# A change to a kernel

A Trainium2 kernel in Tile. Each change is traced through the code before it is run; then its result is given, and at the end why.

## The inputs

From the reference program:

~~~python
kernel_name = 'mk_seq_preln_d1_jaxref_r8_549cf1'
_drawn_inputs = setup_inputs
def setup_inputs(seed: int=0):
    np.random.seed(seed)
    _w = jnp.asarray
    def _L0_attn_setup():
        import jax, jax.numpy as jnp
        import numpy as np
        EPS = 1e-05
        HEADS = 16
        DIM_HEAD = 64
        SCALE = DIM_HEAD ** (-0.5)
        def _layernorm(x, g, b):
            mu = jnp.mean(x, axis=-1, keepdims=True)
            var = jnp.var(x, axis=-1, keepdims=True)
            return (x - mu) * jax.lax.rsqrt(var + EPS) * g + b
        key = jax.random.key(seed)
        ks = jax.random.split(key, 4)
        b, n, dim = (2, 256, 128)
        inner = HEADS * DIM_HEAD
        x = jax.random.normal(ks[0], (b, n, dim), dtype=jnp.float32)
        Wq = jax.random.normal(ks[1], (dim, inner), dtype=jnp.float32) * dim ** (-0.5)
        Wkv = jax.random.normal(ks[2], (dim, 2 * DIM_HEAD), dtype=jnp.float32) * dim ** (-0.5)
        Wo = jax.random.normal(ks[3], (inner, dim), dtype=jnp.float32) * inner ** (-0.5)
        return {'x': x, 'ln1_g': jnp.ones((dim,), jnp.float32), 'ln1_b': jnp.zeros((dim,), jnp.float32), 'Wq': Wq, 'Wkv': Wkv, 'Wo': Wo, 'ln2_g': jnp.ones((dim,), jnp.float32), 'ln2_b': jnp.zeros((dim,), jnp.float32)}
    _L0_attn_in = _L0_attn_setup()
    def _L0_ffn_setup():
        import jax, jax.numpy as jnp
        import numpy as np
        H = 128
        F = 512
        E = 8
        TOP_K = 2
        B, S = (1, 256)
        key = jax.random.key(seed)
        k0, k1, k2, k3 = jax.random.split(key, 4)
        hidden_states = jax.random.normal(k0, (B, S, H), dtype=jnp.float32)
        gate_w = jax.random.normal(k1, (E, H), dtype=jnp.float32) * 0.02
        gate_up_w = jax.random.normal(k2, (E, 2 * F, H), dtype=jnp.float32) * 0.02
        down_w = jax.random.normal(k3, (E, H, F), dtype=jnp.float32) * 0.02
        return {'hidden_states': hidden_states, 'gate_w': gate_w, 'gate_up_w': gate_up_w, 'down_w': down_w}
    _L0_ffn_in = _L0_ffn_setup()
    _d = {'L0_attn_x': _L0_attn_in['x'], 'L0_attn_ln1_g': _L0_attn_in['ln1_g'], 'L0_attn_ln1_b': _L0_attn_in['ln1_b'], 'L0_attn_Wq': _L0_attn_in['Wq'], 'L0_attn_Wkv': _L0_attn_in['Wkv'], 'L0_attn_Wo': _L0_attn_in['Wo'], 'L0_attn_ln2_g': _L0_attn_in['ln2_g'], 'L0_attn_ln2_b': _L0_attn_in['ln2_b'], 'L0_ffn_gate_w': _L0_ffn_in['gate_w'], 'L0_ffn_gate_up_w': _L0_ffn_in['gate_up_w'], 'L0_ffn_down_w': _L0_ffn_in['down_w']}
    _x0 = _d['L0_attn_x']
    _d['L0_attn_x'] = jax.random.normal(jax.random.fold_in(jax.random.key(seed), 1), (4, 512, 128), dtype=_x0.dtype)
    del _x0
    return _d
def setup_inputs(seed=0):
    import zlib
    import numpy as np
    out = dict(_drawn_inputs(seed))
    spreads = {'L0_attn_ln1_g': (1.0, 0.2),
     'L0_attn_ln1_b': (0.0, 0.1),
     'L0_attn_ln2_g': (1.0, 0.2),
     'L0_attn_ln2_b': (0.0, 0.1)}
    factors = {'L0_ffn_gate_w': 8.0, 'L0_ffn_gate_up_w': 8.0, 'L0_ffn_down_w': 8.0}
    for name, (base, spread) in spreads.items():
        noise = np.random.default_rng([zlib.crc32(name.encode()), seed]).standard_normal(out[name].shape)
        drawn = base * np.exp(spread * noise) if base else spread * noise
        out[name] = jnp.asarray(drawn.astype(out[name].dtype))
    for name, factor in factors.items():
        out[name] = (out[name] * factor).astype(out[name].dtype)
    return out
~~~

## The kernel

This version passes the check below.

~~~python
from contextlib import ExitStack
import concourse.bass as bass
import concourse.tile as tile
from concourse import mybir
from concourse.masks import make_identity
from concourse._compat import with_exitstack
F32 = mybir.dt.float32
AF = mybir.ActivationFunctionType
ALU = mybir.AluOpType
AX = mybir.AxisListType
EPS = 1e-05
HEADS = 16
DH = 64
SCALE = DH ** (-0.5)
@with_exitstack
def tile_attention_then_moe(
    ctx: ExitStack,
    tc: tile.TileContext,
    x: bass.AP,
    g1: bass.AP,
    b1: bass.AP,
    wq: bass.AP,
    wkv: bass.AP,
    wo: bass.AP,
    g2: bass.AP,
    b2: bass.AP,
    gate_t: bass.AP,
    gu_t: bass.AP,
    down_t: bass.AP,
    out: bass.AP,
):
    nc = tc.nc
    P = 128
    B, S, D = x.shape
    NT = S // P
    NP = HEADS // 2
    E, F2 = gu_t.shape[1:]
    F = F2 // 2
    NF = F // P
    const = ctx.enter_context(tc.tile_pool(name="const", bufs=1))
    p2 = ctx.enter_context(tc.tile_pool(name="p2", bufs=2))
    p1 = ctx.enter_context(tc.tile_pool(name="p1", bufs=1))
    p4 = ctx.enter_context(tc.tile_pool(name="p4", bufs=4))
    p3 = ctx.enter_context(tc.tile_pool(name="p3", bufs=3))
    small = ctx.enter_context(tc.tile_pool(name="small", bufs=4))
    ps_sc = ctx.enter_context(tc.tile_pool(name="ps_sc", bufs=2, space=bass.MemoryType.PSUM))
    ps_tp = ctx.enter_context(tc.tile_pool(name="ps_tp", bufs=3, space=bass.MemoryType.PSUM))
    ps_av = ctx.enter_context(tc.tile_pool(name="ps_av", bufs=1, space=bass.MemoryType.PSUM))
    xs = []
    for b in range(B):
        xb = const.tile([P, NT, D], F32, tag=f"x{b}", name=f"x{b}")
        nc.sync.dma_start(xb, x[b].rearrange("(c p) d -> p c d", p=P))
        xs.append(xb)
    g1_sb = const.tile([P, 1], F32, tag="g1", name="g1_sb")
    b1_sb = const.tile([P, 1], F32, tag="b1", name="b1_sb")
    nc.scalar.dma_start(g1_sb, g1.rearrange("(p o) -> p o", o=1))
    nc.scalar.dma_start(b1_sb, b1.rearrange("(p o) -> p o", o=1))
    wkk = const.tile([P, 2, DH], F32, tag="wkk", name="wkk")
    wv = const.tile([P, DH], F32, tag="wv", name="wv")
    for j in range(2):
        nc.scalar.dma_start(wkk[:, j, :], wkv[:, 0:DH])
    nc.scalar.dma_start(wv, wkv[:, DH : 2 * DH])
    wq_sb = const.tile([P, NP, P], F32, tag="wq", name="wq_sb")
    nc.scalar.dma_start(wq_sb, wq.rearrange("d (c i) -> d c i", i=P))
    wo_sb = const.tile([P, NP, D], F32, tag="wo", name="wo_sb")
    nc.sync.dma_start(wo_sb, wo.rearrange("(c p) d -> p c d", p=P))
    g2_sb = const.tile([P, D], F32, tag="g2", name="g2_sb")
    b2_sb = const.tile([P, D], F32, tag="b2", name="b2_sb")
    nc.sync.dma_start(g2_sb, g2.partition_broadcast(P))
    nc.sync.dma_start(b2_sb, b2.partition_broadcast(P))
    gate_sb = const.tile([P, E], F32, tag="gate", name="gate_sb")
    nc.sync.dma_start(gate_sb, gate_t)
    gu_sb, down_sb = [], []
    for e in range(E):
        w = const.tile([P, F2], F32, tag=f"gu{e}", name=f"gu{e}")
        nc.sync.dma_start(w, gu_t[:, e, :])
        gu_sb.append(w)
        w = const.tile([P, NF, D], F32, tag=f"down{e}", name=f"down{e}")
        nc.sync.dma_start(w, down_t[:, e])
        down_sb.append(w)
    ident = const.tile([P, P], F32, tag="ident", name="ident")
    make_identity(nc, ident)
    neg_half = const.tile([P, NT], F32, tag="neg_half", name="neg_half")
    nc.gpsimd.memset(neg_half, -0.5)
    rank = const.tile([P, NT, E], F32, tag="rank", name="rank")
    for e in range(E):
        nc.gpsimd.memset(rank[:, :, e : e + 1], float(E - e))
    def normalize(dst, src, tag):
        st = small.tile([P, NT, 6], F32, tag="st", name=f"st_{tag}")
        mv = small.tile([P, NT, 2], F32, tag="mv", name=f"mv_{tag}")
        for c in range(NT):
            nc.vector.bn_stats(st[:, c, :], src[:, c, :])
        for c in range(NT):
            nc.vector.bn_aggr(mv[:, c, :], st[:, c, :])
        ve = small.tile([P, NT], F32, tag="ve", name=f"ve_{tag}")
        nc.vector.tensor_scalar_add(ve, mv[:, :, 1], EPS)
        rstd = small.tile([P, NT], F32, tag="rstd", name=f"rstd_{tag}")
        nc.gpsimd.tensor_tensor(rstd, ve, neg_half, ALU.pow)
        for c in range(NT):
            nc.vector.tensor_scalar(
                dst[:, c, :], src[:, c, :], mv[:, c, 0:1], rstd[:, c : c + 1],
                ALU.subtract, ALU.mult,
            )
    def project(b):
        y = p2.tile([P, NT, D], F32, tag="ln", name=f"y_{b}")
        normalize(y, xs[b], f"a{b}")
        xn = p2.tile([P, NT, D], F32, tag="ln", name=f"xn_{b}")
        normalize(xn, y, f"b{b}")
        tp = ps_tp.tile([P, NT, P], F32, tag="tp", name=f"tp_x_{b}")
        for c in range(NT):
            nc.tensor.transpose(tp[:, c, :], xn[:, c, :], ident)
        xnT = p2.tile([P, NT, P], F32, tag="xnT", name=f"xnT_{b}")
        nc.vector.tensor_scalar(xnT, tp, g1_sb, b1_sb, ALU.mult, ALU.add)
        xnT_flat = xnT.rearrange("p c t -> p (c t)")
        kp = ps_tp.tile([P, S], F32, tag="tp", name=f"kp_{b}")
        nc.tensor.matmul(kp, wkk.rearrange("p j d -> p (j d)"), xnT_flat, start=True, stop=True)
        kT = p2.tile([P, S], F32, tag="kT", name=f"kT_{b}")
        nc.scalar.copy(kT, kp)
        vp = ps_tp.tile([P, NT, DH], F32, tag="tp", name=f"vp_{b}")
        for c in range(NT):
            nc.tensor.matmul(vp[:, c, :], xnT[:, c, :], wv, start=True, stop=True)
        v = p2.tile([P, NT, DH], F32, tag="v", name=f"v_{b}")
        nc.vector.tensor_copy(v, vp)
        qT = p2.tile([P, NP, S], F32, tag="qT", name=f"qT_{b}")
        for c in range(0, NP, 2):
            qp = ps_sc.tile([P, 2, S], F32, tag="sc", name=f"qp_{b}_{c}")
            for j in range(2):
                nc.tensor.matmul(qp[:, j, :], wq_sb[:, c + j, :], xnT_flat, start=True, stop=True)
            if c % 4 == 0:
                nc.scalar.mul(qT[:, c : c + 2, :], qp, SCALE)
            else:
                nc.vector.tensor_scalar_mul(qT[:, c : c + 2, :], qp, SCALE)
        return qT, kT, v
    def attend(b, p, qT, kT, v, oT):
        exT = p2.tile([P, 2, NT, S], F32, tag="exT", name=f"exT_{b}_{p}")
        for t in range(NT):
            sc = ps_sc.tile([P, 2, S], F32, tag="sc", name=f"sc_{b}_{p}_{t}")
            for j in range(2):
                half = slice(j * DH, (j + 1) * DH)
                nc.tensor.matmul(
                    sc[:, j, :], qT[half, p, t * P : (t + 1) * P], kT[half, :],
                    start=True, stop=True,
                )
            nmax = small.tile([P, 2], F32, tag="nmax", name=f"nmax_{b}_{p}_{t}")
            nc.vector.tensor_reduce(nmax, sc, AX.X, ALU.max, negate=True)
            ex = p4.tile([P, 2, S], F32, tag="ex", name=f"ex_{b}_{p}_{t}")
            den = small.tile([P, 2], F32, tag="den", name=f"den_{b}_{p}_{t}")
            for j in range(2):
                nc.scalar.activation(
                    ex[:, j, :], sc[:, j, :], AF.Exp, bias=nmax[:, j : j + 1],
                    accum_out=den[:, j : j + 1],
                )
            rden = small.tile([P, 2], F32, tag="rden", name=f"rden_{b}_{p}_{t}")
            nc.vector.reciprocal(rden, den)
            for j in range(2):
                nc.gpsimd.tensor_scalar_mul(ex[:, j, :], ex[:, j, :], rden[:, j : j + 1])
            for j in range(2):
                tp = ps_tp.tile([P, NT, P], F32, tag="tp", name=f"tp_{b}_{p}_{t}_{j}")
                for c in range(NT):
                    nc.tensor.transpose(tp[:, c, :], ex[:, j, c * P : (c + 1) * P], ident)
                at = exT[:, j, :, t * P : (t + 1) * P]
                if j == 0 and t % 2 == 0:
                    nc.scalar.copy(at, tp)
                else:
                    nc.vector.tensor_copy(at, tp)
        av = ps_av.tile([P, S], F32, tag="av", name=f"av_{b}_{p}")
        for c in range(NT):
            for j in range(2):
                nc.tensor.matmul(
                    av[j * DH : (j + 1) * DH, :], v[:, c, :], exT[:, j, c, :],
                    start=(c == 0), stop=(c == NT - 1),
                )
        nc.scalar.copy(oT[:, p, :], av)
    def output(b, oT, y):
        for t in range(NT):
            yp = ps_tp.tile([P, D], F32, tag="tp", name=f"yp_{b}_{t}")
            for c in range(NP):
                last = nc.tensor.matmul(
                    yp, oT[:, c, t * P : (t + 1) * P], wo_sb[:, c, :],
                    start=(c == 0), stop=(c == NP - 1),
                )
            nc.scalar.copy(y[:, t, :], yp)
        return last
    def between(b, y):
        yn = p2.tile([P, NT, D], F32, tag="ln", name=f"yn_{b}")
        normalize(yn, y, f"c{b}")
        nc.gpsimd.tensor_tensor(yn, yn, g2_sb.unsqueeze(1).to_broadcast([P, NT, D]), ALU.mult)
        nc.gpsimd.tensor_tensor(yn, yn, b2_sb.unsqueeze(1).to_broadcast([P, NT, D]), ALU.add)
        nc.gpsimd.tensor_tensor(xs[b], xs[b], yn, ALU.add)
        hn = p2.tile([P, NT, D], F32, tag="ln", name=f"hn_{b}")
        normalize(hn, xs[b], f"d{b}")
        tp = ps_tp.tile([P, NT, P], F32, tag="tp", name=f"tp_h_{b}")
        for c in range(NT):
            nc.tensor.transpose(tp[:, c, :], hn[:, c, :], ident)
        hT = const.tile([P, NT, P], F32, tag=f"hT{b}", name=f"hT_{b}")
        nc.vector.tensor_copy(hT, tp)
        return hT
    def route(b, hT):
        def t1(what):
            return small.tile([P, NT], F32, tag=what, name=f"{what}_{b}")
        def t8(what):
            return small.tile([P, NT, E], F32, tag=what, name=f"{what}_{b}")
        def wide(a):
            return a.unsqueeze(2).to_broadcast([P, NT, E])
        def first_largest(a, what):
            m, eq, r, hit = t1("m_" + what), t8("eq_" + what), t1("r_" + what), t8("hit_" + what)
            nc.vector.tensor_reduce(m, a, AX.X, ALU.max)
            nc.vector.tensor_tensor(eq, a, wide(m), ALU.is_equal)
            nc.vector.tensor_tensor(eq, eq, rank, ALU.mult)
            nc.vector.tensor_reduce(r, eq, AX.X, ALU.max)
            nc.vector.tensor_tensor(hit, eq, wide(r), ALU.is_equal)
            return hit
        lp = ps_tp.tile([P, NT, E], F32, tag="tp", name=f"lp_{b}")
        for c in range(NT):
            nc.tensor.matmul(lp[:, c, :], hT[:, c, :], gate_sb, start=True, stop=True)
        lmax, lg, pr, ssum, rsum = t1("lmax"), t8("lg"), t8("pr"), t1("ssum"), t1("rsum")
        nc.vector.tensor_reduce(lmax, lp, AX.X, ALU.max)
        nc.vector.tensor_tensor(lg, lp, wide(lmax), ALU.subtract)
        nc.scalar.activation(pr, lg, AF.Exp)
        nc.vector.tensor_reduce(ssum, pr, AX.X, ALU.add)
        nc.vector.reciprocal(rsum, ssum)
        nc.vector.tensor_tensor(pr, pr, wide(rsum), ALU.mult)
        hit1 = first_largest(pr, "a")
        rest = t8("rest")
        nc.vector.scalar_tensor_tensor(rest, hit1, -2.0, pr, ALU.mult, ALU.add)
        hit2 = first_largest(rest, "b")
        top, tsum, trec = t8("top"), t1("tsum"), t1("trec")
        nc.vector.tensor_tensor(top, hit1, hit2, ALU.add)
        nc.vector.tensor_tensor(top, top, pr, ALU.mult)
        nc.vector.tensor_reduce(tsum, top, AX.X, ALU.add)
        nc.vector.reciprocal(trec, tsum)
        comb = const.tile([P, NT, E], F32, tag=f"comb{b}", name=f"comb_{b}")
        nc.vector.tensor_tensor(comb, top, wide(trec), ALU.mult)
        return comb
    def experts(b, hT, comb):
        hT_flat = hT.rearrange("p c t -> p (c t)")
        for e in range(E):
            act = p2.tile([P, NF, S], F32, tag="exT", name=f"act_{b}_{e}")
            for f in range(NF):
                gu = ps_sc.tile([P, 2, S], F32, tag="sc", name=f"gu_{b}_{e}_{f}")
                for j in range(2):
                    at = j * F + f * P
                    nc.tensor.matmul(
                        gu[:, j, :], gu_sb[e][:, at : at + P], hT_flat, start=True, stop=True
                    )
                ge = p3.tile([P, S], F32, tag="ge", name=f"ge_{b}_{e}_{f}")
                nc.scalar.activation(ge, gu[:, 0, :], AF.Gelu)
                nc.vector.tensor_tensor(act[:, f, :], ge, gu[:, 1, :], ALU.mult)
            dn = ps_tp.tile([P, NT, D], F32, tag="tp", name=f"dn_{b}_{e}")
            for c in range(NT):
                for f in range(NF):
                    nc.tensor.matmul(
                        dn[:, c, :], act[:, f, c * P : (c + 1) * P], down_sb[e][:, f, :],
                        start=(f == 0), stop=(f == NF - 1),
                    )
            for c in range(NT):
                nc.vector.scalar_tensor_tensor(
                    xs[b][:, c, :], dn[:, c, :], comb[:, c, e : e + 1], xs[b][:, c, :],
                    ALU.mult, ALU.add,
                )
        nc.sync.dma_start(out[b].rearrange("(c p) d -> p c d", p=P), xs[b])
    hTs, combs, last = [], [], None
    qkv = project(0)
    for b in range(B):
        y = p2.tile([P, NT, D], F32, tag="y", name=f"y_at_{b}")
        oT = p1.tile([P, NP, S], F32, tag="oT", name=f"oT_{b}")
        for p in range(NP):
            attend(b, p, *qkv, oT)
            if p == NP // 2 and b + 1 < B:
                ahead = project(b + 1)
        last = output(b, oT, y)
        if b + 1 < B:
            qkv = ahead
        hTs.append(between(b, y))
        combs.append(route(b, hTs[b]))
    with tc.issue_after(last.ins):
        for b in range(B):
            experts(b, hTs[b], combs[b])
_OUT = ((4, 512, 128), "float32")
def kernel(**inputs):
    import numpy as _np
    import concourse.bacc as _bacc
    import concourse.tile as _tile
    from concourse import mybir as _mybir
    from concourse.bass_utils import run_bass_kernel_spmd as _run
    def given(name):
        return _np.asarray(inputs["L0_" + name])
    gate_up, down = given("ffn_gate_up_w"), given("ffn_down_w")
    E, D, F = down.shape
    laid = {
        "x": given("attn_x"),
        "ln1_g": given("attn_ln1_g"),
        "ln1_b": given("attn_ln1_b"),
        "wq": given("attn_Wq"),
        "wkv": given("attn_Wkv"),
        "wo": given("attn_Wo"),
        "ln2_g": given("attn_ln2_g"),
        "ln2_b": given("attn_ln2_b"),
        "gate_t": given("ffn_gate_w").T,
        "gate_up_t": gate_up.transpose(2, 0, 1),
        "down_t": down.transpose(0, 2, 1).reshape(E, F // 128, 128, D).transpose(2, 0, 1, 3),
    }
    nc = _bacc.Bacc("TRN2", target_bir_lowering=False, num_devices=1)
    arrays, args = {}, []
    for name, a in laid.items():
        a = _np.ascontiguousarray(a)
        arrays[f"in_{name}_dram"] = a
        args.append(nc.dram_tensor(f"in_{name}_dram", a.shape, _mybir.dt.from_np(a.dtype), kind="ExternalInput").ap())
    args.append(nc.dram_tensor("out_0_dram", _OUT[0], _mybir.dt.from_np(_np.dtype(_OUT[1])), kind="ExternalOutput").ap())
    with _tile.TileContext(nc) as tc:
        tile_attention_then_moe(tc, *args)
    r = _run(nc, [arrays], core_ids=[0])
    return r.results[0]["out_0_dram"]
~~~

## The check

Each version is built for the chip and then run in the instruction-level simulator with its race detector on. The run must end, and the outputs must be finite and agree with the reference within bounds. A version can fail by a data race, a semaphore race, a deadlock, NaN or inf, wrong values, a read of memory that it has not written, or a refusal by the build. The simulator fills memory that was never written with NaN and refuses most reads of bytes that still belong to an earlier tile. Tile gives a tile its slot at its first write; tiles of one tag take their slots in the order in which the code first writes them, while other ready work may be reordered; a deadlock over slots is found when the kernel is built.

## Change 1, to the kernel above

~~~diff
--- before.py
+++ after.py
@@ -12,6 +12,7 @@
 HEADS = 16
 DH = 64
 SCALE = DH ** (-0.5)
+TURN = 3
 @with_exitstack
 def tile_attention_then_moe(
     ctx: ExitStack,
@@ -40,7 +41,7 @@
     const = ctx.enter_context(tc.tile_pool(name="const", bufs=1))
     p2 = ctx.enter_context(tc.tile_pool(name="p2", bufs=2))
     p1 = ctx.enter_context(tc.tile_pool(name="p1", bufs=1))
-    p4 = ctx.enter_context(tc.tile_pool(name="p4", bufs=4))
+    p5 = ctx.enter_context(tc.tile_pool(name="p5", bufs=5))
     p3 = ctx.enter_context(tc.tile_pool(name="p3", bufs=3))
     small = ctx.enter_context(tc.tile_pool(name="small", bufs=4))
     ps_sc = ctx.enter_context(tc.tile_pool(name="ps_sc", bufs=2, space=bass.MemoryType.PSUM))
@@ -104,65 +105,76 @@
     def project(b):
         y = p2.tile([P, NT, D], F32, tag="ln", name=f"y_{b}")
         normalize(y, xs[b], f"a{b}")
+        yield
         xn = p2.tile([P, NT, D], F32, tag="ln", name=f"xn_{b}")
         normalize(xn, y, f"b{b}")
+        yield
         tp = ps_tp.tile([P, NT, P], F32, tag="tp", name=f"tp_x_{b}")
         for c in range(NT):
             nc.tensor.transpose(tp[:, c, :], xn[:, c, :], ident)
         xnT = p2.tile([P, NT, P], F32, tag="xnT", name=f"xnT_{b}")
         nc.vector.tensor_scalar(xnT, tp, g1_sb, b1_sb, ALU.mult, ALU.add)
         xnT_flat = xnT.rearrange("p c t -> p (c t)")
+        yield
         kp = ps_tp.tile([P, S], F32, tag="tp", name=f"kp_{b}")
         nc.tensor.matmul(kp, wkk.rearrange("p j d -> p (j d)"), xnT_flat, start=True, stop=True)
         kT = p2.tile([P, S], F32, tag="kT", name=f"kT_{b}")
         nc.scalar.copy(kT, kp)
+        yield
         vp = ps_tp.tile([P, NT, DH], F32, tag="tp", name=f"vp_{b}")
         for c in range(NT):
             nc.tensor.matmul(vp[:, c, :], xnT[:, c, :], wv, start=True, stop=True)
         v = p2.tile([P, NT, DH], F32, tag="v", name=f"v_{b}")
         nc.vector.tensor_copy(v, vp)
+        yield
         qT = p2.tile([P, NP, S], F32, tag="qT", name=f"qT_{b}")
-        for c in range(0, NP, 2):
-            qp = ps_sc.tile([P, 2, S], F32, tag="sc", name=f"qp_{b}_{c}")
-            for j in range(2):
-                nc.tensor.matmul(qp[:, j, :], wq_sb[:, c + j, :], xnT_flat, start=True, stop=True)
-            if c % 4 == 0:
-                nc.scalar.mul(qT[:, c : c + 2, :], qp, SCALE)
+        for c in range(NP):
+            qp = ps_tp.tile([P, S], F32, tag="tp", name=f"qp_{b}_{c}")
+            nc.tensor.matmul(qp, wq_sb[:, c, :], xnT_flat, start=True, stop=True)
+            if c % 2 == 0:
+                nc.scalar.mul(qT[:, c, :], qp, SCALE)
             else:
-                nc.vector.tensor_scalar_mul(qT[:, c : c + 2, :], qp, SCALE)
-        return qT, kT, v
-    def attend(b, p, qT, kT, v, oT):
-        exT = p2.tile([P, 2, NT, S], F32, tag="exT", name=f"exT_{b}_{p}")
-        for t in range(NT):
-            sc = ps_sc.tile([P, 2, S], F32, tag="sc", name=f"sc_{b}_{p}_{t}")
-            for j in range(2):
-                half = slice(j * DH, (j + 1) * DH)
-                nc.tensor.matmul(
-                    sc[:, j, :], qT[half, p, t * P : (t + 1) * P], kT[half, :],
-                    start=True, stop=True,
-                )
-            nmax = small.tile([P, 2], F32, tag="nmax", name=f"nmax_{b}_{p}_{t}")
-            nc.vector.tensor_reduce(nmax, sc, AX.X, ALU.max, negate=True)
-            ex = p4.tile([P, 2, S], F32, tag="ex", name=f"ex_{b}_{p}_{t}")
-            den = small.tile([P, 2], F32, tag="den", name=f"den_{b}_{p}_{t}")
-            for j in range(2):
-                nc.scalar.activation(
-                    ex[:, j, :], sc[:, j, :], AF.Exp, bias=nmax[:, j : j + 1],
-                    accum_out=den[:, j : j + 1],
-                )
-            rden = small.tile([P, 2], F32, tag="rden", name=f"rden_{b}_{p}_{t}")
-            nc.vector.reciprocal(rden, den)
-            for j in range(2):
-                nc.gpsimd.tensor_scalar_mul(ex[:, j, :], ex[:, j, :], rden[:, j : j + 1])
-            for j in range(2):
-                tp = ps_tp.tile([P, NT, P], F32, tag="tp", name=f"tp_{b}_{p}_{t}_{j}")
-                for c in range(NT):
-                    nc.tensor.transpose(tp[:, c, :], ex[:, j, c * P : (c + 1) * P], ident)
-                at = exT[:, j, :, t * P : (t + 1) * P]
-                if j == 0 and t % 2 == 0:
-                    nc.scalar.copy(at, tp)
-                else:
-                    nc.vector.tensor_copy(at, tp)
+                nc.vector.tensor_scalar_mul(qT[:, c, :], qp, SCALE)
+            if c == NP - 1:
+                qkv[b] = qT, kT, v
+            yield
+    def scores(b, p, t):
+        qT, kT, _ = qkv[b]
+        sc = ps_sc.tile([P, 2, S], F32, tag="sc", name=f"sc_{b}_{p}_{t}")
+        for j in range(2):
+            half = slice(j * DH, (j + 1) * DH)
+            nc.tensor.matmul(
+                sc[:, j, :], qT[half, p, t * P : (t + 1) * P], kT[half, :], start=True, stop=True
+            )
+        return sc
+    def weigh(b, p, t, sc):
+        nmax = small.tile([P, 2], F32, tag="nmax", bufs=6, name=f"nmax_{b}_{p}_{t}")
+        nc.vector.tensor_reduce(nmax, sc, AX.X, ALU.max, negate=True)
+        ex = p5.tile([P, 2, S], F32, tag="ex", name=f"ex_{b}_{p}_{t}")
+        den = small.tile([P, 2], F32, tag="den", bufs=6, name=f"den_{b}_{p}_{t}")
+        for j in range(2):
+            nc.scalar.activation(
+                ex[:, j, :], sc[:, j, :], AF.Exp, bias=nmax[:, j : j + 1],
+                accum_out=den[:, j : j + 1],
+            )
+        return ex, den
+    def divide(b, p, t, ex, den):
+        rden = small.tile([P, 2], F32, tag="rden", bufs=6, name=f"rden_{b}_{p}_{t}")
+        nc.vector.reciprocal(rden, den)
+        for j in range(2):
+            nc.gpsimd.tensor_scalar_mul(ex[:, j, :], ex[:, j, :], rden[:, j : j + 1])
+    def turn(b, p, t, ex, exT):
+        for j in range(2):
+            tp = ps_tp.tile([P, NT, P], F32, tag="tp", name=f"tp_{b}_{p}_{t}_{j}")
+            for c in range(NT):
+                nc.tensor.transpose(tp[:, c, :], ex[:, j, c * P : (c + 1) * P], ident)
+            at = exT[:, j, :, t * P : (t + 1) * P]
+            if j == 0:
+                nc.scalar.copy(at, tp)
+            else:
+                nc.vector.tensor_copy(at, tp)
+    def values(b, p, exT, oT):
+        v = qkv[b][2]
         av = ps_av.tile([P, S], F32, tag="av", name=f"av_{b}_{p}")
         for c in range(NT):
             for j in range(2):
@@ -170,17 +182,61 @@
                     av[j * DH : (j + 1) * DH, :], v[:, c, :], exT[:, j, c, :],
                     start=(c == 0), stop=(c == NT - 1),
                 )
-        nc.scalar.copy(oT[:, p, :], av)
-    def output(b, oT, y):
+            if c == NT - 1:
+                nc.scalar.copy(oT[:, p, :], av)
+            yield
+    def output(b, oT):
+        y = p2.tile([P, NT, D], F32, tag="y", name=f"y_at_{b}")
         for t in range(NT):
             yp = ps_tp.tile([P, D], F32, tag="tp", name=f"yp_{b}_{t}")
             for c in range(NP):
-                last = nc.tensor.matmul(
+                last[0] = nc.tensor.matmul(
                     yp, oT[:, c, t * P : (t + 1) * P], wo_sb[:, c, :],
                     start=(c == 0), stop=(c == NP - 1),
                 )
             nc.scalar.copy(y[:, t, :], yp)
-        return last
+            yield
+        hTs.append(between(b, y))
+        yield
+        combs.append(route(b, hTs[b]))
+        yield
+    def advance(rows):
+        while rows:
+            if next(rows[0], rows) is not rows:
+                return
+            rows.pop(0)
+    def attention():
+        steps = [(b, p, t) for b in range(B) for p in range(NP) for t in range(NT)]
+        per = NP * NT
+        held, exTs, oTs, rows, others = {}, {}, {}, [], []
+        for _ in project(0):
+            pass
+        for i in range(len(steps) + TURN + NT + 1):
+            if i < len(steps):
+                held[i] = [scores(*steps[i])]
+            if 0 <= i - TURN < len(steps):
+                b, p, t = steps[i - TURN]
+                if t == 0:
+                    exTs[b, p] = p2.tile([P, 2, NT, S], F32, tag="exT", name=f"exT_{b}_{p}")
+                turn(b, p, t, held.pop(i - TURN)[0], exTs[b, p])
+            advance(rows)
+            if 0 <= i - TURN < len(steps) and t == NT - 1:
+                if p == 0:
+                    oTs[b] = p1.tile([P, NP, S], F32, tag="oT", name=f"oT_{b}")
+                rows.append(values(b, p, exTs.pop((b, p)), oTs[b]))
+            if 0 <= i - 1 < len(steps):
+                divide(*steps[i - 1], *held[i - 1])
+            if i < len(steps):
+                held[i] = weigh(*steps[i], *held[i])
+            done = i - TURN - NT
+            if done >= 0 and done % per == per - 1:
+                others.insert(0, output(done // per, oTs[done // per]))
+            if i < len(steps) and i % per == per // 2 - 2 and i // per + 1 < B:
+                others.append(project(i // per + 1))
+            advance(others)
+        for piece in others:
+            for _ in piece:
+                pass
     def between(b, y):
         yn = p2.tile([P, NT, D], F32, tag="ln", name=f"yn_{b}")
         normalize(yn, y, f"c{b}")
@@ -259,21 +315,10 @@
                     ALU.mult, ALU.add,
                 )
         nc.sync.dma_start(out[b].rearrange("(c p) d -> p c d", p=P), xs[b])
-    hTs, combs, last = [], [], None
-    qkv = project(0)
-    for b in range(B):
-        y = p2.tile([P, NT, D], F32, tag="y", name=f"y_at_{b}")
-        oT = p1.tile([P, NP, S], F32, tag="oT", name=f"oT_{b}")
-        for p in range(NP):
-            attend(b, p, *qkv, oT)
-            if p == NP // 2 and b + 1 < B:
-                ahead = project(b + 1)
-        last = output(b, oT, y)
-        if b + 1 < B:
-            qkv = ahead
-        hTs.append(between(b, y))
-        combs.append(route(b, hTs[b]))
-    with tc.issue_after(last.ins):
+    hTs, combs, qkv, last = [], [], {}, [None]
+    with tc.manual_schedule():
+        attention()
+    with tc.issue_after(last[0].ins):
         for b in range(B):
             experts(b, hTs[b], combs[b])
 _OUT = ((4, 512, 128), "float32")
~~~

### Trace

1. Hunks in order.
   - `TURN = 3` is new.
   - Pool `p4` (4 bufs) becomes `p5` (5 bufs) for tag `ex`, 4096 bytes a slot.
   - `project` becomes a generator; `qp` moves from `ps_sc` to `ps_tp` tag `tp` as `[P, S]`, and `qkv[b]` is set at `c == NP - 1`.
   - `attend` splits into `scores`, `weigh`, `divide`, `turn` and the generator `values`; `nmax`, `den` and `rden` get `bufs=6`.
   - `output` becomes a generator that also runs `between` and `route`, with `last[0]`.
   - `advance` and `attention` are new.
   - The main body runs `attention()` under `tc.manual_schedule()`.

2. Space. The old total must be near the limit, so it is added up in bytes per partition, small tiles padded to 32.
   - const: xs 8192, g1 and b1 64, wkk 512, wv 256, wq 4096, wo 4096, g2 and b2 1024, gate 32, gu 32768, down 16384, ident 512, neg_half 32, rank 128, hT 8192, comb 512. Sum 76800.
   - p2: ln 4096, xnT 4096, kT 4096, v 2048, qT 32768, exT 32768, y 4096. Sum 83968.
   - p1 16384; p5 5 × 4096 = 20480; p3 6144.
   - small: st, mv, ve, rstd 192 × 4 = 768; nmax, den, rden 96 × 6 = 576; route's nine narrow and eight wide tags (288 + 1024) × 4 = 5248. Sum 6592.
   - Total 210368. The Trainium skill's SBUF page gives 224 KiB less 16 KiB, so about 208 KiB; about 2,500 bytes remain. It fits, narrowly.

3. PSUM. `sc` is `[P, 2, 512]` fp32, two banks, times 2 bufs: 4 banks. `tp` has 3 and `av` has 1. The sum is 8 of 8. The new `qp` is `[128, 512]` fp32, 2 KiB, exactly one bank, so its matmul stays in a bank.

4. `held` by hand.
   - i=0: `held[0] = [sc]`; no turn; `0 <= i - TURN` is false, so the unset `t` is not read; no divide; `held[0] = (ex, den)`.
   - i=1: `divide(*steps[0], *held[0])` receives ex and den.
   - i=3: `held.pop(0)[0]` is ex of step 0, divided at i=1.
   - i=130: pops 127, which was divided at i=128.
   
   Does a turn ever get `sc` instead of ex? Entry i is replaced in iteration i, three iterations earlier. No.

5. Slots of the score path. `weigh(i)` first writes `ex` i after `turn(i-3)` has been issued, so at most three ex tiles are live of 5. `sc` i is read only by `weigh(i)`; two slots are enough. `den` lives from i to i+1, of 6. `nmax` and `rden` are used within a single iteration.

6. `values` and `exT`. With q = p + 8b, `exT` q is first written at i=4q+3 and its last turn is at 4q+6. The row is appended at 4q+6 after `advance(rows)`, so c=0..3 run at 4q+7..4q+10. At 4q+11 the generator ends, `rows.pop(0)` follows, and the next row (appended at 4q+10) starts in the same call. No drift builds up. `exT` q+2 is first written at 4q+11, one iteration after the last read of q. Two slots suffice in issue order.
   Could c=0 precede the last turn? The append comes after `turn(...)` with `t == NT - 1`, so all four token blocks exist.

7. `av`, one bank. The group is now open over four iterations, with score, transpose and projection matmuls between. Those write other tiles, hence other banks, so no foreign `first_mm` reaches this bank. Both j groups use `start=(c == 0)` in it, on partitions 0–63 and 64–127. The PSUM page confines the clear to the bank and the quadrants written, so j=1 does not clear j=0. The next `av` starts at 4q+11, after the copy issued at 4q+10.

8. `project` timing. project(1) is appended at i=14 and advanced in that iteration. It has 5 + 8 = 13 yields: y, xn, xnT, kT, v at 14..18 and the `qp` columns at 19..26. `qkv[1]` is set at 26; `scores` first needs it at i=32. project(2) starts at 46 and project(3) at 78, with the same margin. project(0) is drained before the loop.
   Does project(2) take slots still read? `qT_2` and `kT_2` reuse batch 0, whose last scores were at i=31. `v_2`, at i=50, reuses `v_0`, last read at i=38 (q=7, 4·7+10). These reuses are ordered.

9. `output` and the single `oT` slot. done = i − 7 reaches 31 at i=38. There `advance(rows)` has just issued c=3 of q=7 and the copy into `oT[:, 7, :]`, and it stands ahead of `others.insert`. `output(0)` therefore reads eight written columns, t=0..3 at i=38..41, `between` at 42 and `route` at 43.
   `oT_1` is named by `p1.tile` at i=38, before `oT_0` is read. Would that take the slot? A tile gets its slot at its first write, which is q=8, c=3 at 4·8+10 = 42. `output(0)` issued its last matmul at 41. The gap is one iteration, yet sufficient; inside 42 rows come first and `between` does not read `oT`.

10. Shared tag `ln`. project(b+1) takes y and xn in its first two steps; xn is last read at its third. `between(0)` runs at 42 in one step, after project(1) ended at 26 and before project(2) at 46. No generator holds an `ln` tile across another's use. `xs[b]` is altered by `between(b)` long after project(b) read it.

11. Tail. The range is 136, so i ends at 135. The last row (q=31) runs 131..134; done = 127 at 134 inserts `output(3)`; i=135 advances t=1; the closing loop drains t=2, t=3, `between` and `route`. `hTs` and `combs` fill in order 0..3, and `last[0]` is set before `issue_after`.

12. `advance`: `next(rows[0], rows)` gives None at a yield, which is not `rows`, so it returns; at the end it pops. On an empty list nothing happens.

13. Deadlock under `tc.manual_schedule()`. Its code is not printed. If it keeps the written order, every slot's last reader is written before the next tenant's first write (steps 5 to 10), so no queue waits on a later instruction of its own. `experts` follow in code and reuse `exT`, `sc` and `tp` after their last attention tenants.

14. Operands. GpSimd touches only ex and rden in SBUF; `qp` is read by ScalarE and VectorE, which may read PSUM. Each VectorE operation has at most one PSUM tensor. The arithmetic per element is unchanged: the same scale, max, exp, division and accumulation order.

15. Weighing. No fault was found. The riskiest new access is the write to `oT_1` at i=42 in a pool of one slot, closed by `done = i - TURN - NT` with four one-per-iteration reads ending at 41. The remaining doubt is the thin SBUF margin and the unseen manual scheduling. A pass is expected.

Verdict before the run: it passes the check (chance of passing: 87 in 100).

### Result

The version passed the check. It also gave the right result on a Trainium2 chip.

## Why change 1 passed

A near version deadlocked:

~~~text
DeadlockException: Deadlock detected!
Tile exT_0_4_764 (needed by I-770, InstTensorCopy from kernel.py::173) is waiting for a slot of tag 'exT' of pool 'p2' (bufs=2); all of that tag's slots are held by exT_0_2_491, exT_0_3_618.
Tile tp_0_4_1_0_796 (needed by I-797, InstMatmult from kernel.py::170) is waiting for a slot of tag 'tp' of pool 'ps_tp' (bufs=3); all of that tag's slots are held by qp_1_0_790, tp_0_4_0_0_765, tp_0_4_0_1_771.
If the tiles on a line above must be live at the same time, raise bufs= for their tag or give some of them another tag.
  line 354, in kernel: with _tile.TileContext(nc) as tc:
~~~

From that version to this one:

~~~diff
--- before.py
+++ after.py
@@ -201,4 +201,9 @@
         combs.append(route(b, hTs[b]))
         yield
+    def advance(rows):
+        while rows:
+            if next(rows[0], rows) is not rows:
+                return
+            rows.pop(0)
     def attention():
         steps = [(b, p, t) for b in range(B) for p in range(NP) for t in range(NT)]
@@ -215,7 +220,5 @@
                     exTs[b, p] = p2.tile([P, 2, NT, S], F32, tag="exT", name=f"exT_{b}_{p}")
                 turn(b, p, t, held.pop(i - TURN)[0], exTs[b, p])
-            if rows:
-                if next(rows[0], 0) == 0:
-                    rows.pop(0)
+            advance(rows)
             if 0 <= i - TURN < len(steps) and t == NT - 1:
                 if p == 0:
@@ -231,7 +234,5 @@
             if i < len(steps) and i % per == per // 2 - 2 and i // per + 1 < B:
                 others.append(project(i // per + 1))
-            if others:
-                if next(others[0], 0) == 0:
-                    others.pop(0)
+            advance(others)
         for piece in others:
             for _ in piece:
~~~

The deciding place is `exT`, with two slots under an order that is likely kept as written in `tc.manual_schedule()`. With q = p + 8b, the tile of q+2 is first written by `turn` at i = 4q+11. In this version `values` has issued all four reads of q by then. They run at 4q+7 to 4q+10, because `advance` pops a finished generator and starts the next row in the same call.

The near version's `if next(rows[0], 0) == 0:` and `rows.pop(0)` spent a whole iteration on the pop. Row 0 ran at 7..10, the pop at 11, row 1 at 12..15, the pop at 16, row 2 at 17..20. `turn` for p=4 first writes its tile at i=19, when the c=3 read of p=2 is still to be written at 20.

The message names this: `exT_0_4_764` waits while `exT_0_2_491` and `exT_0_3_618` hold the slots. TensorE then stops at `tp_0_4_1_0_796`, whose three slots are held by `tp_0_4_0_0_765`, `tp_0_4_0_1_771` and `qp_1_0_790` (written at i=19). The copy out of `tp_0_4_0_0_765` is the stuck I-770 itself, the copy out of `tp_0_4_0_1_771` writes the same waiting `exT` tile, and `nc.scalar.mul` out of `qp_1_0_790` is written after I-770 on the same engine. The freeing c=3 matmul is written behind the stopped transpose. The safe rule is to write a slot's last reader before its next tenant's first write. It is sufficient, not necessary: in the near version `exT_0_3` is first written at i=15, ahead of the c=3 read of p=1 in the same iteration, and the message shows that it got its slot. The deadlock needs TensorE to be stopped before the freeing read, as it was at i=20.

The trace in hindsight. Step 6 decided it: `rows.pop(0)` and the next row "starts in the same call. No drift builds up". Recounted: c=3 of q at 4q+10, first write of q+2 at 4q+11. The space total 210368, the projection times 14 to 26 and the `oT` gap of 41 to 42 also hold.

No step's conclusion is false here. The words of step 14, that GpSimd "touches only ex and rden", hold for the score path alone: `normalize` and `between` also run GpSimd operations, on SBUF tiles only, so GpSimd still touches no PSUM.

Step 13 rests on the unseen body of `tc.manual_schedule()` and says so. It cites steps 5 to 10 for "every slot", though those do not go through tag `tp`; the code does, since each `tp` reader is written directly after its producer. The passes settle the doubts over the SBUF margin and the manual order for this version.

To carry over. When a kernel is split into generators advanced once per iteration under a manual schedule, count whether exhausting a generator costs an iteration, and compare each tile's last read with the first write of the tile that takes its slot.
